# A change to a kernel

A Trainium2 kernel in raw Bass. Each change is traced through the code before it is run; then its result is given, and at the end why.

## The inputs

The reference program's inputs, by name, type and shape:

~~~text
x: float32 [6250, 64]
src: int32 [206250]
dst: int32 [206250]
edge_attr_16: float32 [206250, 16]
L0_gnn_We: float32 [2, 16, 64]
L0_gnn_be: float32 [2, 64]
L0_gnn_Wpre: float32 [2, 128, 64]
L0_gnn_bpre: float32 [2, 64]
L0_gnn_Wpost: float32 [2, 448, 64]
L0_gnn_bpost: float32 [2, 64]
L0_gnn_Wlin: float32 [2, 64, 64]
L0_gnn_blin: float32 [2, 64]
L0_gnn_gamma: float32 [2, 64]
L0_gnn_beta: float32 [2, 64]
~~~

## The kernel

This version passes the check below. Parts that the changes do not touch are left out, as marked.

~~~python
import concourse.bass as bass
from concourse import mybir
from contextlib import ExitStack
P = 128
N, F, ED, LAYERS = 6250, 64, 16, 2
E = 206250
GC = 8
COLS = -(-E // P)
NG = -(-COLS // GC)
LASTG = COLS - (NG - 1) * GC
LASTC = E - (P - 1) * COLS
SLOTS = 4
NSLOTS = 8
XSLOTS = 4
NT = -(-N // P)
NL = N - (NT - 1) * P
CHUNK = 625
NCH = E // CHUNK
ZROW = P * COLS
SW = 3 * F
NEG = GC * ED
CW = NEG + 2 * GC
BIG = 1.0e38
EPS = 1e-5
def gnn_program(nc, x, src, dst, ea, We, be, Wpre, bpre, Wpost, bpost, Wlin, blin, gamma, beta, out):
    f32, i32 = mybir.dt.float32, mybir.dt.int32
    ALU = mybir.AluOpType
    ACT = mybir.ActivationFunctionType
    AX = mybir.AxisListType
    y_dram = nc.dram_tensor("y_rows", (N, F), f32, kind="Internal").ap()
    st_dram = nc.dram_tensor("edge_states", (ZROW + 1, SW), f32, kind="Internal").ap()
    ctx = ExitStack()
    with ctx:
        def sb(name, shape, dt=f32):
            return ctx.enter_context(nc.sbuf_tensor(name, shape, dt))
        def sem(name):
            return ctx.enter_context(nc.semaphore(name))
        comb = sb("comb", [P, NG, NEG + GC])
        src_all = sb("src_all", [P, COLS], i32)
        x_all = sb("x_all", [P, NT, F])
        o_all = sb("o_all", [P, NT, F])
# ... lines 42 to 46 left out
        tsb = sb("tsb", [P, 2, 2 * P])
        xp = sb("xp", [P, XSLOTS, 2 * F])
        ident = sb("ident", [P, P])
        ones = sb("ones", [P, P])
        shiftm = sb("shiftm", [P, P])
        wrapm = sb("wrapm", [P, P])
        bdmask = sb("bdmask", [P, GC])
        bd = sb("bd", [P, LAYERS, GC * F])
        bd1 = sb("bd1", [P, LAYERS, 2 * F])
        rw = sb("rw", [P, LAYERS, 4, F])
        w64 = sb("w64", [F, LAYERS, 2, F])
        we = sb("we", [ED, LAYERS, F])
        weT = sb("weT", [F, GC, ED])
        bcol = sb("bcol", [F, LAYERS, 2])
        brow = sb("brow", [1, LAYERS, 4, F])
        wide_rows = sb("wide_rows", [P, LAYERS, 5, F])
# ... lines 63 to 84 left out
        links = sb("links", [P, 2, P])
        linkb = sb("linkb", [P, 2, P])
        before = sb("before", [P, 2, P])
# ... lines 88 to 99 left out
        wn = early[:, 0:LAYERS * 4 * F].rearrange("p (l a b) -> p l a b", l=LAYERS, a=4)
        iorow = carryT[:, 0, 0:P // 2].bitcast(mybir.dt.bfloat16)
        iorow_i = carryT[:, 1, :].bitcast(i32)
        wT = tsb[0:F, :, :].rearrange("p a b -> p (a b)").rearrange("p (a b) -> p a b", a=4)
        diag2 = tsb[:, 0, :].rearrange("p (a b) -> p a b", a=2)
        zrow = fixr[0:1, :]
        gath = rows[:, 0:SLOTS * GC * F].rearrange("p (s c) -> p s c", s=SLOTS)
        chunks = rows[:, :].bitcast(i32).rearrange("p (s c) -> p s c", s=SLOTS)
        agg = rows[:, 0:NSLOTS * SW].rearrange("p (s c) -> p s c", s=NSLOTS)
        nidx = idx[:, :, :].rearrange("p a b -> p (a b)")
        bcolw = before[0:F, :, :]
        h_ps = ctx.enter_context(nc.psum_tensor("h_ps", [P, 4, 512], f32))
        t_ps = ctx.enter_context(nc.psum_tensor("t_ps", [P, 2, 512], f32))
        o_ps = ctx.enter_context(nc.psum_tensor("o_ps", [P, 2, 512], f32))
        dst_in, src_in, x_loaded, w_in, fst_in = (sem(n) for n in (
            "dst_in", "src_in", "x_loaded", "w_in", "fst_in"))
        ea_in = [sem(f"ea_in{k}") for k in range(3)]
        zero_in, wpost_in = sem("zero_in"), sem("wpost_in")
        act_step, dve_step, pool_step = sem("act_step"), sem("dve_step"), sem("pool_step")
        first_bc, first_ready = sem("first_bc"), sem("first_ready")
        cidx_ready, chunk_counted, le_done = sem("cidx_ready"), sem("chunk_counted"), sem("le_done")
        chunk_got = [sem(f"chunk_got{s}") for s in range(SLOTS)]
        masks_ready = sem("masks_ready")
        w_col, w_t, w_tc, w_p, w_pc = sem("w_col"), sem("w_t"), sem("w_tc"), sem("w_p"), sem("w_pc")
        ends_ready, starts_ps = sem("ends_ready"), sem("starts_ps")
        onehot_ready, onehot_used = sem("onehot_ready"), sem("onehot_used")
        link_in, link_ps, logs_ready, logsum_ps = sem("link_in"), sem("link_ps"), sem("logs_ready"), sem("logsum_ps")
        x_ready, x_chunk, x_relu, x_scaled, pair_staged, pair_T, pair_Tc, pair_y, pair_yc = (sem(n) for n in (
            "x_ready", "x_chunk", "x_relu", "x_scaled", "pair_staged", "pair_T", "pair_Tc", "pair_y", "pair_yc"))
        y_stored = sem("y_stored")
        idx_staged, const_staged, ea_T, ea_Tc, h_ready, state_done = (sem(n) for n in (
            "idx_staged", "const_staged", "ea_T", "ea_Tc", "h_ready", "state_done"))
# ... lines 132 to 140 left out
        turn = sem("turn")
        res_ready, res_stored = sem("res_ready"), sem("res_stored")
        def linker(eng, s):
            n = [0]
            def link(ins):
                n[0] += 1
                ins.then_inc(s, 1)
                eng.wait_ge(s, n[0])
            return link
        def around(eng, total, slots, step, head=1, tail=1, between={}):
            full = total // slots
            for n in range(head * slots):
                step(n // slots, n % slots)
            cuts = [head, *sorted(between), full - tail]
            for i0, i1 in zip(cuts, cuts[1:]):
                if i0 in between:
                    between[i0]()
                with eng.Fori(i0, i1) as i:
                    for s in range(slots):
                        step(i, s)
            for n in range((full - tail) * slots, total):
                step(n // slots, n % slots)
        def known(i):
            return isinstance(i, int)
        def is0(i):
            return known(i) and i == 0
        def ahead(i, s, k, slots, total):
            if known(i) and slots * i + s + k >= total:
                return None
            return i + (s + k) // slots, (s + k) % slots
        def uses(layer, s, total, slots=SLOTS):
            return layer * len(range(s, total, slots))
        def ea_loads(piece):
            g0, g1 = ea_pieces[piece]
            return 16 * sum((min(g1, c // GC) > g0) + (min(g1, c // GC) < g1 and c % GC > 0) for c in (COLS, COLS, LASTC))
        def columns(i, s):
            return LASTG if known(i) and SLOTS * i + s == NG - 1 else GC
        def rows_got(l, s, i):
            short = GC - LASTG if s == (NG - 1) % SLOTS else 0
            return 16 * (GC * uses(l, s, NG) - short * l + (columns(i, s) - GC) + GC) + 16 * GC * i
        def states_after(l, i, s):
            return 3 * (COLS * l + GC * s + columns(i, s)) + 3 * GC * SLOTS * i
        PAIRS = NT // 2
        STEPS = PAIRS + 1
        ea_pieces = [(0, 64), (64, 128), (128, NG)]
        norm_chunks = [(t, min(t + 8, NT)) for t in range(0, NT, 8)]
        CH = 4
        assert NT == 2 * PAIRS + 1 and NT % NSLOTS == 1 and NCH * CHUNK == E
        def stage_pairs(eng, copy, l, before_put):
            def put(i, s):
                before_put(i, s)
                if known(i) and 2 * i + s == PAIRS:
                    copy(xp[:, s, 0:F], x_all[:, NT - 1, :]).then_inc(pair_staged, 1)
                else:
                    copy(xp[:, s, :], x_all[:, bass.ds(4 * i + 2 * s, 2), :].rearrange("p a b -> p (a b)")).then_inc(pair_staged, 1)
            def take(i, s):
                n = STEPS * l + s
                k = F if known(i) and 2 * i + s == PAIRS else P
                eng.wait_ge(pair_T, n + 1 + 2 * i)
                if l > 0 or not is0(i):
                    eng.wait_ge(pair_y, n - 1 + 2 * i)
                copy(tsb[0:k, s, 0:P], t_ps[0:k, s, 0:P]).then_inc(pair_Tc, 1)
            def first():
                put(0, 0)
                put(0, 1)
                take(0, 0)
            def step(i, s):
                if ahead(i, s, 2, 2, STEPS):
                    put(*ahead(i, s, 2, 2, STEPS))
                if ahead(i, s, 1, 2, STEPS):
                    take(*ahead(i, s, 1, 2, STEPS))
            return first, step
        block = ctx.enter_context(nc.Block())
        @block.sync
        def _(sp):
            sp.dma_start(fst[0:1, :], dst.rearrange("(c k) -> k c", k=CHUNK)[0:1, :], allow_slow_non_contiguous=True).then_inc(fst_in, 16)
            sp.wait_ge(pool_step, 4)
            cut = (P - 1) // 16 * 16
            def load_columns(tile, dram, s):
                v = dram[0:(P - 1) * COLS].rearrange("(p c) -> p c", c=COLS)
                sp.dma_start(tile[0:cut, :], v[0:cut, :]).then_inc(s, 16)
                sp.dma_start(tile[cut:P - 1, :], v[cut:P - 1, :]).then_inc(s, 16)
                sp.dma_start(tile[P - 1:P, 0:LASTC], dram[(P - 1) * COLS:E].rearrange("(p c) -> p c", p=1)).then_inc(s, 16)
            body = ea[0:(P - 1) * COLS, :].rearrange("(p c) k -> p (c k)", c=COLS)
            last = ea[(P - 1) * COLS:E, :].rearrange("(p c) k -> p (c k)", p=1)
            def load_ea(piece):
                g0, g1 = ea_pieces[piece]
                for p0, p1, v, cols in ((0, cut, body, COLS), (cut, P - 1, body, COLS), (P - 1, P, last, LASTC)):
                    q0 = 0 if v is body else P - 1
                    gf = min(g1, cols // GC)
                    if gf > g0:
                        sp.dma_start(comb[p0:p1, g0:gf, 0:NEG],
                                     v[p0 - q0:p1 - q0, g0 * NEG:gf * NEG].rearrange("p (g c) -> p g c", c=NEG)).then_inc(ea_in[piece], 16)
                    if gf < g1 and cols % GC:
                        sp.dma_start(comb[p0:p1, gf, 0:cols % GC * ED],
                                     v[p0 - q0:p1 - q0, gf * NEG:cols * ED]).then_inc(ea_in[piece], 16)
# ... lines 237 to 259 left out
            for l in range(LAYERS):
                third = (NT - 1) // 3
                for t0 in range(0, NT - 1, third):
                    sp.wait_ge(pair_yc, STEPS * l + (t0 + third) // 2)
                    sp.dma_start(y_dram[t0 * P:(t0 + third) * P, :].rearrange("(t p) f -> p t f", p=P),
                                 o_all[:, t0:t0 + third, :]).then_inc(y_stored, 16)
                sp.wait_ge(pair_yc, STEPS * (l + 1))
                sp.dma_start(y_dram[(NT - 1) * P:N, :], o_all[0:NL, NT - 1, :]).then_inc(y_stored, 16)
                def store(i, s):
                    sp.wait_ge(state_done, states_after(l, i, s))
                    c0, k = GC * SLOTS * i + GC * s, columns(i, s)
                    sp.dma_start(st_v[:, bass.ds(c0, k), :], states[:, s, 0:k, :]).then_inc(stored[s], 16)
                if l == 0:
                    sp.wait_ge(pool_step, 18)
                around(sp, NG, SLOTS, store, tail=0,
                       between={} if l else {2: lambda: load_ea(1), 9: lambda: load_ea(2)})
            sp.wait_ge(var_ps, LAYERS)
            sp.dma_start(x_all[:, 0:NT - 1, :], x[0:(NT - 1) * P, :].rearrange("(t p) f -> p t f", p=P)).then_inc(x_loaded, 16)
            sp.dma_start(x_all[0:NL, NT - 1, :], x[(NT - 1) * P:N, :]).then_inc(x_loaded, 16)
            for k, (t0, t1_) in enumerate(norm_chunks):
                sp.wait_ge(res_ready, k + 1)
                if t1_ < NT:
                    sp.dma_start(out[t0 * P:t1_ * P, :].rearrange("(t p) f -> p t f", p=P), o_all[:, t0:t1_, :]).then_inc(res_stored, 16)
                else:
                    sp.dma_start(out[t0 * P:N, :], o_all[0:NL, t0, :]).then_inc(res_stored, 16)
# ... lines 285 to 362 left out
        def _(act):
            link = linker(act, act_step)
            def stage_chunk(i, s):
                act.wait_ge(le_done, SLOTS * i + s + 1)
                act.activation(idx[:, s, 0:1], le[:, bass.ds(SLOTS * i + s, 1)], ACT.Relu, bias=minus1[:, 0:1]).then_inc(cidx_ready, 1)
            def count(i, s):
                act.wait_ge(chunk_got[s], 16 * i + 16)
                t = SLOTS * i + s
                act.activation(chunks[:, s, :].bitcast(f32), chunks[:, s, :], ACT.Sign, bias=nidh[:, bass.ds(t, 1)],
                               scale=-1.0, accum_out=sg[:, bass.ds(t, 1)]).then_inc(chunk_counted, 1)
            def chunk_step(i, s):
                count(i, s)
                if ahead(i, s, SLOTS, SLOTS, NT):
                    stage_chunk(i + 1, s)
            full, half = NT // SLOTS, NT // SLOTS // 2
            for s in range(SLOTS):
                stage_chunk(0, s)
            for s in range(SLOTS):
# ... lines 381 to 393 left out
            def edges(l):
                def stage_idx(i, s):
                    k = columns(i, s)
                    act.copy(idx[:, s, 0:k], src_all[:, bass.ds(GC * SLOTS * i + GC * s, k)]).then_inc(idx_staged, 1)
                def stage_const(i, s):
                    g = bass.ds(SLOTS * i + s, 1)
                    act.copy(stage[:, s, 0:NEG + GC], comb[:, g, :].rearrange("p o c -> p (o c)"))
                    act.activation(stage[:, s, NEG + GC:CW], comb[:, g, NEG:NEG + GC].rearrange("p o c -> p (o c)"),
                                   ACT.Copy, bias=-BIG, scale=BIG).then_inc(const_staged, 1)
                def take(i, s):
                    n = NG * l + s + SLOTS * i
                    act.wait_ge(ea_T, n + 1)
                    if l > 0 or not is0(i) or s >= 2:
                        act.wait_ge(h_ready, n - 1)
                    act.copy(eaT[:, s % 2, :], t_ps[:, s % 2, 0:P]).then_inc(ea_Tc, 1)
                for s in range(SLOTS):
                    stage_idx(0, s)
                    stage_const(0, s)
                take(0, 0)
                def step(i, s):
                    if ahead(i, s, 1, SLOTS, NG):
                        take(*ahead(i, s, 1, SLOTS, NG))
                    if ahead(i, s, SLOTS, SLOTS, NG):
                        act.wait_ge(got[s], rows_got(l, s, i))
                        stage_idx(i + 1, s)
                        act.wait_ge(state_done, states_after(l, i, s))
                        stage_const(i + 1, s)
                around(act, NG, SLOTS, step, between={} if l else {
                    g0 // SLOTS - 1: (lambda k: lambda: act.wait_ge(ea_in[k], ea_loads(k)))(k)
                    for k, (g0, _) in enumerate(ea_pieces) if k})
            def nodes(l):
                def stage_idx(i, s):
                    act.copy(nidx[:, s:s + 1], end_i[:, bass.ds(NSLOTS * i + s, 1)]).then_inc(nidx_staged, 1)
                def stage_x(i, s):
                    act.copy(xp[:, s % XSLOTS, F:2 * F], x_all[:, bass.ds(NSLOTS * i + s, 1), :].rearrange("p o c -> p (o c)")).then_inc(nx_staged, 1)
# ... lines 429 to 434 left out
                def step(i, s):
                    n = NT * l + s
                    act.wait_ge(node_T, 2 * n + 2 + 2 * NSLOTS * i)
                    if l > 0 or not is0(i) or s >= 2:
                        act.wait_ge(node_o, n - 1 + NSLOTS * i)
                    act.copy(tsb[:, s % 2, :], t_ps[:, s % 2, 0:2 * P]).then_inc(node_Tc, 1)
                    if ahead(i, s, XSLOTS, NSLOTS, NT):
                        stage_x(*ahead(i, s, XSLOTS, NSLOTS, NT))
                    if ahead(i, s, NSLOTS, NSLOTS, NT):
                        stage_idx(i + 1, s)
                around(act, NT, NSLOTS, step)
            def logs():
                act.wait_ge(onehot_used, NT)
                act.activation(small[:, 8:9], o_ps[:, 0, NT - 1:NT], ACT.Ln, bias=1.0).then_inc(act_step, 1)
                act.activation(dhi[:, 0, 0:NT - 1], o_ps[:, 0, 0:NT - 1], ACT.Ln, bias=1.0, accum_out=small[:, 9:10]).then_inc(logs_ready, 1)
                act.activation(amp[:, :], cnt[:, :], ACT.Ln, bias=1.0).then_inc(logs_ready, 1)
            def norm(l):
                for k, (t0, t1_) in enumerate(norm_chunks):
                    act.wait_ge(sq_in, 1 + len(norm_chunks) * l + k + 1)
                    act.activation(x_all[:, t0:t1_, :], o_all[:, t0:t1_, :], ACT.Square).then_inc(sq_ready, 1)
                act.wait_ge(var_in, l + 2)
                act.activation(stat[:, 2, :], stat[:, 1, :], ACT.Sqrt).then_inc(std_ready, 1)
            def project(l):
                def relu(i, s):
                    if s:
                        return
                    act.wait_ge(x_chunk, i + 1)
                    k = 1 if known(i) and CH * i == NT - 1 else CH
                    act.activation(x_all[:, bass.ds(CH * i, k), :], o_all[:, bass.ds(CH * i, k), :], ACT.Relu).then_inc(x_relu, 1)
                    act.wait_ge(x_relu, i + 1)
                    act.sem_inc(turn, 1)
                first, step = stage_pairs(act, act.copy, l, relu)
                first()
                around(act, STEPS, 2, step)
            act.wait_ge(masks_ready, 1 + (LASTG < GC))
            act.wait_ge(src_in, 48)
            act.wait_ge(ea_in[0], ea_loads(0))
            for l in range(LAYERS):
                edges(l)
# ... lines 474 to 480 left out
        def _(dve):
            link = linker(dve, dve_step)
            def wide(ap):
                return ap.unsqueeze(2).broadcast_to([P, NT, F])
# ... lines 485 to 496 left out
            def le_step(i, s):
                t = SLOTS * i + s
                if s >= 2 or not is0(i):
                    dve.wait_ge(le_done, t - 1)
                dve.tensor_scalar(o_ps[:, s % 2, 0:NCH], first_b[:, :], nid[:, bass.ds(t, 1)], None,
                                  ALU.is_le, ALU.add, accum_out=le[:, bass.ds(t, 1)]).then_inc(le_done, 1)
            around(dve, NT, SLOTS, le_step, tail=0)
            dve.wait_ge(x_loaded, 32)
            link(dve.tensor_reduce(s1[:, 0, :], o_all[:, :, :], AX.X, ALU.add))
            link(dve.tensor_scalar(s1[:, 0, :], s1[:, 0, :], 1.0 / F, None, ALU.mult))
            dve.tensor_tensor(x_all[:, :, :], o_all[:, :, :], wide(s1[:, 0, :]), ALU.subtract).then_inc(sq_in, 1)
            for l in range(LAYERS):
                dve.wait_ge(w_in, 16 * 11 * LAYERS)
                if l:
                    dve.wait_ge(w_p, 4 * l)
                dve.tensor_copy(bcolw[:, :, :], bcol[:, l, :].unsqueeze(2).broadcast_to([F, 2, P])).then_inc(w_col, 1)
                dve.wait_ge(w_t, 2 * l + 1)
                dve.tensor_copy(weT[:, :, :], h_ps[0:F, 0, 0:ED].unsqueeze(1).broadcast_to([F, GC, ED])).then_inc(w_tc, 1)
                dve.wait_ge(w_t, 2 * l + 2)
                dve.tensor_copy(wT[:, :, :], h_ps[0:F, 1, :].rearrange("p (a b) -> p a b", a=4)).then_inc(w_tc, 1)
                dve.wait_ge(w_p, 4 * l + 4)
                dve.tensor_tensor(bd[:, l, :].rearrange("p (j f) -> p j f", j=GC),
                                  h_ps[:, 2, 0:F].unsqueeze(1).broadcast_to([P, GC, F]),
                                  bdmask[:, :].unsqueeze(2).broadcast_to([P, GC, F]), ALU.mult)
                dve.tensor_copy(rw[:, l, :, :], h_ps[:, 3, 0:4 * F].rearrange("p (a b) -> p a b", a=4))
                dve.tensor_copy(wide_rows[:, l, 0:3, :], h_ps[:, 2, F:4 * F].rearrange("p (a b) -> p a b", a=3))
                dve.tensor_copy(wide_rows[:, l, 3:5, :], h_ps[:, 3, 4 * F:6 * F].rearrange("p (a b) -> p a b", a=2)).then_inc(w_pc, 1)
            dve.wait_ge(sq_ready, 1)
            link(dve.tensor_reduce(s1[:, 1, :], o_all[:, :, :], AX.X, ALU.add))
            dve.tensor_scalar(s1[:, 1, :], s1[:, 1, :], 1.0 / F, EPS, ALU.mult, ALU.add).then_inc(var_in, 1)
            dve.wait_ge(std_ready, 1)
            link(dve.reciprocal(s1[:, 3, :], s1[:, 2, :]))
            link(dve.tensor_tensor(x_all[:, :, :], x_all[:, :, :], wide(s1[:, 3, :]), ALU.mult))
            dve.tensor_scalar(x_all[:, :, :], x_all[:, :, :], 0.0, None, ALU.max).then_inc(x_ready, 1)
            def y_out(l, i, s):
                dve.wait_ge(pair_y, STEPS * l + s + 1 + 2 * i)
                k = 1 if known(i) and 2 * i + s == PAIRS else 2
                dve.tensor_tensor(o_all[:, bass.ds(4 * i + 2 * s, k), :].rearrange("p a b -> p (a b)"), o_ps[:, s, 0:k * F],
                                  wide_rows[:, l, 0:k, :].rearrange("p a b -> p (a b)"), ALU.add).then_inc(pair_yc, 1)
            dve.wait_ge(x_ready, 1)
            dve.wait_ge(w_pc, LAYERS)
            first, pair_step = stage_pairs(dve, dve.tensor_copy, 0, lambda i, s: None)
            first()
            def first_y(i, s):
                pair_step(i, s)
                y_out(0, i, s)
            around(dve, STEPS, 2, first_y)
            dve.wait_ge(dst_in, 48)
            link(dve.tensor_copy(dst_f[:, :], dst_i[:, :]))
            dve.memset(same[:, 0:1], 0.0)
# ... lines 547 to 607 left out
            def edges(l):
                def step(i, s):
                    dve.wait_ge(h_ready, NG * l + s + 1 + SLOTS * i)
                    if l > 0 or not is0(i):
                        dve.wait_ge(stored[s], 16 * uses(l, s, NG) + 16 * i)
                    for c in range(columns(i, s)):
                        n = 3 * (COLS * l + GC * s + c)
                        if l > 0 or not is0(i) or s or c:
                            dve.wait_ge(state_done, n + 3 * GC * SLOTS * i)
                        last = states[:, s, c - 1, :] if c else states[:, (s - 1) % SLOTS, GC - 1, :]
                        h = h_ps[:, s, c * F:(c + 1) * F]
                        one = stage[:, s, NEG + c:NEG + c + 1]
                        neg = stage[:, s, NEG + GC + c:NEG + GC + c + 1]
                        for k, (mask, op0, op1) in enumerate(((neg, ALU.add, ALU.max), (neg, ALU.subtract, ALU.min),
                                                              (one, ALU.mult, ALU.add))):
                            dve.scalar_tensor_tensor(out=states[:, s, c, k * F:(k + 1) * F], in0=last[:, k * F:(k + 1) * F],
                                                     scalar=mask, in1=h, op0=op0, op1=op1).then_inc(state_done, 1)
                around(dve, NG, SLOTS, step, tail=0)
                dve.wait_ge(tail_T, 2 * l + 2)
                dve.tensor_tensor(before[:, 0, 1:P], t_ps[:, 0, 0:P - 1], linkb[:, 0, 1:P], ALU.add)
                link(dve.tensor_tensor(before[0:F, 1, 1:P], t_ps[0:F, 0, P:2 * P - 1], links[0:F, 0, 1:P], ALU.mult))
                dve.tensor_tensor_scan(carryT[0:F, 0, :], linkb[0:F, 1, :], before[0:F, 0, :], -BIG, ALU.add, ALU.max)
                dve.tensor_tensor_scan(carryT[F:P, 0, :], linkb[F:P, 1, :], before[F:P, 0, :], BIG, ALU.add, ALU.min)
                dve.tensor_tensor_scan(carryT[0:F, 1, :], links[0:F, 1, :], before[0:F, 1, :], 0.0, ALU.mult, ALU.add).then_inc(carry_T, 1)
                dve.wait_ge(carry_back, 2 * l + 2)
                dve.wait_ge(fix_got, 16 * (l + 1))
                dve.tensor_tensor(fixr[:, 0:F], fixr[:, 0:F], t_ps[:, 1, 0:F], ALU.max)
                dve.tensor_tensor(fixr[:, F:2 * F], fixr[:, F:2 * F], t_ps[:, 1, F:2 * F], ALU.min)
                dve.tensor_tensor(fixr[:, 2 * F:SW], fixr[:, 2 * F:SW], t_ps[:, 1, 2 * F:SW], ALU.add).then_inc(fix_ready, 1)
# ... lines 637 to 651 left out
                def step(i, s):
                    if ahead(i, s, 2, NSLOTS, NT):
                        mean(*ahead(i, s, 2, NSLOTS, NT))
                    output(i, s)
# ... lines 656 to 658 left out
            def norm(l, last):
# ... lines 660 to 662 left out
                def rows_of(ap, k):
                    return ap.unsqueeze(1).broadcast_to([P, k, F])
# ... lines 665 to 679 left out
                        dve.scalar_tensor_tensor(out=o, in0=o, scalar=0.0, in1=x_all[:, t0:t1_, :],
                                                 op0=ALU.max, op1=ALU.add).then_inc(res_ready, 1)
                    return
                def scale(i):
                    k = 1 if known(i) and CH * i == NT - 1 else CH
                    o = o_all[:, bass.ds(CH * i, k), :]
                    dve.tensor_tensor(o, o, rows_of(stat[:, 3, :], k), ALU.mult).then_inc(x_scaled, 1)
                    dve.wait_ge(x_scaled, i + 1)
                    dve.tensor_tensor(o, o, rows_of(wide_rows[:, l, 4, :], k), ALU.add).then_inc(x_chunk, 1)
                def step(i, s):
                    if s == 0 and not (known(i) and CH * (i + 2) >= NT):
                        scale(i + 2)
                    y_out(l + 1, i, s)
                scale(0)
                scale(1)
                around(dve, STEPS, 2, step, tail=2)
            for l in range(LAYERS):
                edges(l)
                if l == 0:
# ... lines 699 to 702 left out
        def _(pe):
            pe.wait_ge(first_bc, 2)
            pe.matmul(o_ps[:, 0, 0:NCH], ones[0:1, :], fstf[0:1, :], start=True, stop=True).then_inc(first_ready, 1)
            pe.wait_ge(pool_step, 16)
            small_loads, row_loads = 11 * LAYERS, 7
            pe.wait_ge(dve_step, 1)
            for l in range(LAYERS):
                pe.wait_ge(w_in, 16 * small_loads)
                pe.wait_ge(wpost_in, 16 * row_loads * LAYERS)
                if l:
                    pe.wait_ge(w_pc, l)
                pe.transpose(h_ps[0:F, 0, 0:ED], we[:, l, :], ident[0:ED, 0:ED]).then_inc(w_t, 1)
                for k in range(4):
                    t = pe.transpose(h_ps[0:F, 1, k * P:(k + 1) * P], wn[:, l, k, :], ident[:, :])
                t.then_inc(w_t, 1)
                pe.wait_ge(w_tc, 2 * l + 2)
                pe.matmul(h_ps[:, 2, 0:F], weT[:, :, :].rearrange("p a b -> p (a b)"), w64[:, l, 0, :], start=True, stop=True).then_inc(w_p, 1)
                for k in range(4):
                    m = pe.matmul(h_ps[:, 3, k * F:(k + 1) * F], wT[:, k, :], w64[:, l, 1, :], start=True, stop=True)
                m.then_inc(w_p, 1)
                pe.wait_ge(w_col, l + 1)
                for k, j in enumerate((0, 0, 1)):
                    to = h_ps[:, 2, (k + 1) * F:(k + 2) * F]
                    pe.matmul(to, bcolw[:, j, :], w64[:, l, j, :], start=True, stop=False)
                    m = pe.matmul(to, ones[0:1, :], brow[0:1, l, j, :], start=False, stop=True)
                m.then_inc(w_p, 1)
                pe.matmul(h_ps[:, 3, 4 * F:6 * F], ones[0:1, :], brow[0:1, l, 2:4, :].rearrange("p a b -> p (a b)"), start=True, stop=True).then_inc(w_p, 1)
            def project(l):
                def turn(i, s):
                    n = STEPS * l + s
                    pe.wait_ge(pair_staged, n + 1 + 2 * i)
                    if not is0(i) or l:
                        pe.wait_ge(pair_Tc, n - 1 + 2 * i)
                    if known(i) and 2 * i + s == PAIRS:
                        pe.transpose(t_ps[0:F, s, 0:P], xp[:, s, 0:F], ident[:, :]).then_inc(pair_T, 1)
                    else:
                        pe.transpose(t_ps[:, s, 0:P], xp[:, s, :], ident[:, :]).then_inc(pair_T, 1)
                def step(i, s):
                    n = STEPS * l + s
                    if ahead(i, s, 1, 2, STEPS):
                        turn(*ahead(i, s, 1, 2, STEPS))
                    pe.wait_ge(pair_Tc, n + 1 + 2 * i)
                    if not is0(i) or l:
                        pe.wait_ge(pair_yc, n - 1 + 2 * i)
                    k = F if known(i) and 2 * i + s == PAIRS else P
                    pe.matmul(o_ps[:, s, 0:k], tsb[0:k, s, 0:P], bd1[0:k, l, 0:k], start=True, stop=True).then_inc(pair_y, 1)
                turn(0, 0)
                around(pe, STEPS, 2, step)
            pe.wait_ge(w_pc, LAYERS)
            pe.wait_ge(le_done, NT)
            project(0)
            pe.wait_ge(pair_yc, PAIRS + 1)
            pe.wait_ge(link_in, 1)
            pe.matmul(o_ps[:, 1, 0:2], shiftm[:, :], small[:, 0:2], start=True, stop=True).then_inc(link_ps, 1)
            pe.wait_ge(link_in, 2)
            pe.matmul(o_ps[:, 1, 0:2 * P], ones[:, :], diag2[:, :, :].rearrange("p a b -> p (a b)"), start=True, stop=True).then_inc(link_ps, 1)
            pe.wait_ge(ends_ready, 1)
            pe.matmul(o_ps[:, 1, 0:NT], shiftm[:, :], ends[:, :], start=True, stop=False)
# ... lines 761 to 769 left out
            def log_sum():
                pe.wait_ge(logs_ready, 2)
                pe.wait_ge(act_step, 1)
                pe.matmul(o_ps[:, 1, 0:1], ones[0:NL, :], small[0:NL, 8:9], start=True, stop=True)
                pe.matmul(o_ps[:, 1, 1:2], ones[:, :], small[:, 9:10], start=True, stop=True).then_inc(logsum_ps, 1)
            def edges(l):
                def turn(i, s):
                    n = NG * l + s + SLOTS * i
                    pe.wait_ge(const_staged, n + 1)
                    if l > 0 or not is0(i) or s >= 2:
                        pe.wait_ge(ea_Tc, n - 1)
                    pe.transpose(t_ps[:, s % 2, 0:P], stage[:, s, 0:NEG], ident[:, :]).then_inc(ea_T, 1)
                turn(0, 0)
                def step(i, s):
                    if ahead(i, s, 1, SLOTS, NG):
                        turn(*ahead(i, s, 1, SLOTS, NG))
                    pe.wait_ge(ea_Tc, NG * l + s + 1 + SLOTS * i)
                    if not is0(i) or l:
                        if is0(i):
                            pe.wait_ge(state_done, 3 * COLS * l)
                        else:
                            pe.wait_ge(state_done, 3 * (COLS * l + GC * (s + 1)) + 3 * GC * SLOTS * (i - 1))
                    pe.matmul(h_ps[:, s, :], eaT[:, s % 2, :], bd[:, l, :], start=True, stop=False)
                    pe.wait_ge(got[s], rows_got(l, s, i))
                    pe.matmul(h_ps[:, s, :], ident[:, :], gath[:, s, :], start=False, stop=True).then_inc(h_ready, 1)
                around(pe, NG, SLOTS, step)
                tail = states[:, (NG - 1) % SLOTS, LASTG - 1, :]
                pe.wait_ge(state_done, 3 * COLS * (l + 1))
                pe.wait_ge(ea_Tc, NG * (l + 1))
                pe.transpose(t_ps[:, 0, 0:P], tail[:, 0:P], ident[:, :]).then_inc(tail_T, 1)
                pe.transpose(t_ps[0:F, 0, P:2 * P], tail[:, P:SW], ident[:, :]).then_inc(tail_T, 1)
                pe.wait_ge(carry_T, l + 1)
                pe.transpose(t_ps[:, 1, 0:P], carryT[:, 0, :], ident[:, :]).then_inc(carry_back, 1)
                pe.transpose(t_ps[:, 1, P:P + F], carryT[0:F, 1, :], ident[0:F, 0:F]).then_inc(carry_back, 1)
            def sum_tiles(bank, tile, t0, start):
                if known(t0) and t0 == NT - 1:
                    return pe.matmul(h_ps[:, bank, 0:F], ones[0:NL, :], tile[0:NL, NT - 1, :], start=start, stop=True)
                return pe.matmul(h_ps[:, bank, :], ones[:, :], tile[:, bass.ds(t0, 8), :].rearrange("p a b -> p (a b)"), start=start, stop=False)
            def nodes(l):
                def turn(i, s):
                    n = NT * l + s
                    pe.wait_ge(mean_ready, n + 1 + NSLOTS * i)
                    pe.wait_ge(nx_staged, n + 1 + NSLOTS * i)
                    if not is0(i) or l or s >= 2:
                        pe.wait_ge(node_Tc, n - 1 + NSLOTS * i)
                    if is0(i) and s < 2:
                        pe.wait_ge(fix_ready, l + 1)
                    pe.transpose(t_ps[:, s % 2, 0:P], agg[:, s, 0:P], ident[:, :]).then_inc(node_T, 1)
                    pe.transpose(t_ps[:, s % 2, P:2 * P], xp[:, s % XSLOTS, :], ident[:, :]).then_inc(node_T, 1)
                def step(i, s):
                    n = NT * l + s
                    if ahead(i, s, 1, NSLOTS, NT):
                        turn(*ahead(i, s, 1, NSLOTS, NT))
                    pe.wait_ge(node_Tc, n + 1 + NSLOTS * i)
                    if not is0(i) or l or s >= 2:
                        pe.wait_ge(node_done, 2 * n - 2 + 2 * NSLOTS * i)
                    pe.matmul(o_ps[:, s % 2, 0:P], tsb[:, s % 2, 0:P], rw[:, l, 0:2, :].rearrange("p a b -> p (a b)"), start=True, stop=False)
                    pe.matmul(o_ps[:, s % 2, 0:P], tsb[:, s % 2, P:2 * P], rw[:, l, 2:4, :].rearrange("p a b -> p (a b)"), start=False, stop=True).then_inc(node_o, 1)
                    if s == 3 and not is0(i):
                        pe.wait_ge(node_done, 2 * NT * l + 2 * NSLOTS * i)
                        sum_tiles(0, o_all, NSLOTS * (i - 1), known(i) and i == 1)
# ... lines 831 to 835 left out
            def squares(l):
                for k, (t0, t1_) in enumerate(norm_chunks):
                    pe.wait_ge(sq_ready, 1 + len(norm_chunks) * l + k + 1)
                    m = sum_tiles(1, x_all, t0, k == 0)
                m.then_inc(var_ps, 1)
# ... lines 841 to 848 left out
_INS = ["x", "src", "dst", "edge_attr_16", "L0_gnn_We", "L0_gnn_be", "L0_gnn_Wpre", "L0_gnn_bpre", "L0_gnn_Wpost",
        "L0_gnn_bpost", "L0_gnn_Wlin", "L0_gnn_blin", "L0_gnn_gamma", "L0_gnn_beta"]
def kernel(**inputs):
# ... lines 852 to 857 left out
    for name in _INS:
        a = _np.ascontiguousarray(inputs[name])
        arrays[f"in_{name}"] = a
        args.append(nc.dram_tensor(f"in_{name}", a.shape, _mybir.dt.from_np(a.dtype), kind="ExternalInput").ap())
    out = nc.dram_tensor("out_0", (N, F), _mybir.dt.float32, kind="ExternalOutput").ap()
# ... lines 863 to 866 left out
~~~

## The check

Each version is built for the chip and then run in the instruction-level simulator with its race detector on. The run must end, and the outputs must be finite and agree with the reference within bounds. A version can fail by a data race, a semaphore race, a deadlock, NaN or inf, wrong values, a read of memory that it has not written, or a refusal by the build. The simulator fills memory that was never written with NaN and refuses most reads of bytes that still belong to an earlier tile. The race detector takes semaphore waits and drains, with what follows from them, as order. Queue order serves between TensorE's matmuls and transposes, except in the row-tile case below; on another engine it does not order a compute instruction's write after an earlier compute instruction's read, whatever the distance. It also counts as data races, when nothing orders them, two engines on one PSUM bank and 32-partition quadrant, reads included; two matmuls from different row tiles of one tiling mode into one bank and quadrant; and two Pool instructions in which different Q7 cores both read or both write the same 16 partitions, the cores being counted from each operand's start partition. A wait on an engine's compute instruction covers its earlier compute instructions. Most reads of SBUF or PSUM bytes last written under another tensor's name are refused, padding included.

## Change 1, to the kernel above

~~~diff
--- before.py
+++ after.py
@@ -11,6 +11,7 @@
 LASTC = E - (P - 1) * COLS
 SLOTS = 4
 NSLOTS = 8
+PSLOTS = 4
 XSLOTS = 4
 NT = -(-N // P)
 NL = N - (NT - 1) * P
@@ -56,7 +57,6 @@
         rw = sb("rw", [P, LAYERS, 4, F])
         w64 = sb("w64", [F, LAYERS, 2, F])
         we = sb("we", [ED, LAYERS, F])
-        weT = sb("weT", [F, GC, ED])
         bcol = sb("bcol", [F, LAYERS, 2])
         brow = sb("brow", [1, LAYERS, 4, F])
         wide_rows = sb("wide_rows", [P, LAYERS, 5, F])
@@ -100,27 +100,29 @@
         wn = early[:, 0:LAYERS * 4 * F].rearrange("p (l a b) -> p l a b", l=LAYERS, a=4)
         iorow = carryT[:, 0, 0:P // 2].bitcast(mybir.dt.bfloat16)
         iorow_i = carryT[:, 1, :].bitcast(i32)
-        wT = tsb[0:F, :, :].rearrange("p a b -> p (a b)").rearrange("p (a b) -> p a b", a=4)
+        tsb4 = tsb[:, :, :].rearrange("p a b -> p (a b)").rearrange("p (a b) -> p a b", a=PSLOTS)
+        wT = [tsb4[0:F, :, :], xp[0:F, :, :]]
+        weT = [linkb[0:F, l, :].rearrange("p (a b) -> p a b", a=GC) for l in range(LAYERS)]
+        bcolw = [before[0:F, :, :], links[0:F, :, :]]
         diag2 = tsb[:, 0, :].rearrange("p (a b) -> p a b", a=2)
         zrow = fixr[0:1, :]
         gath = rows[:, 0:SLOTS * GC * F].rearrange("p (s c) -> p s c", s=SLOTS)
         chunks = rows[:, :].bitcast(i32).rearrange("p (s c) -> p s c", s=SLOTS)
         agg = rows[:, 0:NSLOTS * SW].rearrange("p (s c) -> p s c", s=NSLOTS)
         nidx = idx[:, :, :].rearrange("p a b -> p (a b)")
-        bcolw = before[0:F, :, :]
         h_ps = ctx.enter_context(nc.psum_tensor("h_ps", [P, 4, 512], f32))
         t_ps = ctx.enter_context(nc.psum_tensor("t_ps", [P, 2, 512], f32))
         o_ps = ctx.enter_context(nc.psum_tensor("o_ps", [P, 2, 512], f32))
         dst_in, src_in, x_loaded, w_in, fst_in = (sem(n) for n in (
             "dst_in", "src_in", "x_loaded", "w_in", "fst_in"))
-        ea_in = [sem(f"ea_in{k}") for k in range(3)]
+        ea_in = [sem(f"ea_in{k}") for k in range(4)]
         zero_in, wpost_in = sem("zero_in"), sem("wpost_in")
         act_step, dve_step, pool_step = sem("act_step"), sem("dve_step"), sem("pool_step")
         first_bc, first_ready = sem("first_bc"), sem("first_ready")
         cidx_ready, chunk_counted, le_done = sem("cidx_ready"), sem("chunk_counted"), sem("le_done")
         chunk_got = [sem(f"chunk_got{s}") for s in range(SLOTS)]
         masks_ready = sem("masks_ready")
-        w_col, w_t, w_tc, w_p, w_pc = sem("w_col"), sem("w_t"), sem("w_tc"), sem("w_p"), sem("w_pc")
+        w_t, w_tc, w_p, w_pc = sem("w_t"), sem("w_tc"), sem("w_p"), sem("w_pc")
         ends_ready, starts_ps = sem("ends_ready"), sem("starts_ps")
         onehot_ready, onehot_used = sem("onehot_ready"), sem("onehot_used")
         link_in, link_ps, logs_ready, logsum_ps = sem("link_in"), sem("link_ps"), sem("logs_ready"), sem("logsum_ps")
@@ -151,7 +153,7 @@
             full = total // slots
             for n in range(head * slots):
                 step(n // slots, n % slots)
-            cuts = [head, *sorted(between), full - tail]
+            cuts = [*sorted({head, *between}), full - tail]
             for i0, i1 in zip(cuts, cuts[1:]):
                 if i0 in between:
                     between[i0]()
@@ -182,33 +184,36 @@
             return 3 * (COLS * l + GC * s + columns(i, s)) + 3 * GC * SLOTS * i
         PAIRS = NT // 2
         STEPS = PAIRS + 1
-        ea_pieces = [(0, 64), (64, 128), (128, NG)]
+        ea_pieces = [(0, 16), (16, 64), (64, 128), (128, NG)]
         norm_chunks = [(t, min(t + 8, NT)) for t in range(0, NT, 8)]
         CH = 4
+        w_banks = [(2, 3), (0, 1)]
+        y_ps = [o_ps[:, 0, :], o_ps[:, 1, :], t_ps[:, 0, :], t_ps[:, 1, :]]
         assert NT == 2 * PAIRS + 1 and NT % NSLOTS == 1 and NCH * CHUNK == E
         def stage_pairs(eng, copy, l, before_put):
             def put(i, s):
                 before_put(i, s)
-                if known(i) and 2 * i + s == PAIRS:
+                if known(i) and PSLOTS * i + s == PAIRS:
                     copy(xp[:, s, 0:F], x_all[:, NT - 1, :]).then_inc(pair_staged, 1)
                 else:
-                    copy(xp[:, s, :], x_all[:, bass.ds(4 * i + 2 * s, 2), :].rearrange("p a b -> p (a b)")).then_inc(pair_staged, 1)
+                    copy(xp[:, s, :], x_all[:, bass.ds(2 * PSLOTS * i + 2 * s, 2), :].rearrange("p a b -> p (a b)")).then_inc(pair_staged, 1)
             def take(i, s):
                 n = STEPS * l + s
-                k = F if known(i) and 2 * i + s == PAIRS else P
-                eng.wait_ge(pair_T, n + 1 + 2 * i)
+                k = F if known(i) and PSLOTS * i + s == PAIRS else P
+                eng.wait_ge(pair_T, n + 1 + PSLOTS * i)
                 if l > 0 or not is0(i):
-                    eng.wait_ge(pair_y, n - 1 + 2 * i)
-                copy(tsb[0:k, s, 0:P], t_ps[0:k, s, 0:P]).then_inc(pair_Tc, 1)
+                    eng.wait_ge(pair_y, n + 1 - PSLOTS + PSLOTS * i)
+                copy(tsb4[0:k, s, :], h_ps[0:k, s, 0:P]).then_inc(pair_Tc, 1)
             def first():
-                put(0, 0)
-                put(0, 1)
+                for s in range(PSLOTS):
+                    put(0, s)
                 take(0, 0)
+                take(0, 1)
             def step(i, s):
-                if ahead(i, s, 2, 2, STEPS):
-                    put(*ahead(i, s, 2, 2, STEPS))
-                if ahead(i, s, 1, 2, STEPS):
-                    take(*ahead(i, s, 1, 2, STEPS))
+                if ahead(i, s, PSLOTS, PSLOTS, STEPS):
+                    put(i + 1, s)
+                if ahead(i, s, 2, PSLOTS, STEPS):
+                    take(*ahead(i, s, 2, PSLOTS, STEPS))
             return first, step
         block = ctx.enter_context(nc.Block())
         @block.sync
@@ -272,7 +277,7 @@
                 if l == 0:
                     sp.wait_ge(pool_step, 18)
                 around(sp, NG, SLOTS, store, tail=0,
-                       between={} if l else {2: lambda: load_ea(1), 9: lambda: load_ea(2)})
+                       between={} if l else {1: lambda: load_ea(1), 6: lambda: load_ea(2), 14: lambda: load_ea(3)})
             sp.wait_ge(var_ps, LAYERS)
             sp.dma_start(x_all[:, 0:NT - 1, :], x[0:(NT - 1) * P, :].rearrange("(t p) f -> p t f", p=P)).then_inc(x_loaded, 16)
             sp.dma_start(x_all[0:NL, NT - 1, :], x[(NT - 1) * P:N, :]).then_inc(x_loaded, 16)
@@ -374,7 +379,7 @@
                 count(i, s)
                 if ahead(i, s, SLOTS, SLOTS, NT):
                     stage_chunk(i + 1, s)
-            full, half = NT // SLOTS, NT // SLOTS // 2
+            full, half = NT // SLOTS, 5
             for s in range(SLOTS):
                 stage_chunk(0, s)
             for s in range(SLOTS):
@@ -456,16 +461,18 @@
                 act.activation(stat[:, 2, :], stat[:, 1, :], ACT.Sqrt).then_inc(std_ready, 1)
             def project(l):
                 def relu(i, s):
-                    if s:
+                    if s % 2:
                         return
-                    act.wait_ge(x_chunk, i + 1)
-                    k = 1 if known(i) and CH * i == NT - 1 else CH
-                    act.activation(x_all[:, bass.ds(CH * i, k), :], o_all[:, bass.ds(CH * i, k), :], ACT.Relu).then_inc(x_relu, 1)
-                    act.wait_ge(x_relu, i + 1)
+                    c = 2 * i + s // 2
+                    act.wait_ge(x_chunk, c + 1)
+                    k = 1 if known(c) and CH * c == NT - 1 else CH
+                    tiles = bass.ds(2 * PSLOTS * i + 2 * s, k)
+                    act.activation(x_all[:, tiles, :], o_all[:, tiles, :], ACT.Relu).then_inc(x_relu, 1)
+                    act.wait_ge(x_relu, c + 1)
                     act.sem_inc(turn, 1)
                 first, step = stage_pairs(act, act.copy, l, relu)
                 first()
-                around(act, STEPS, 2, step)
+                around(act, STEPS, PSLOTS, step)
             act.wait_ge(masks_ready, 1 + (LASTG < GC))
             act.wait_ge(src_in, 48)
             act.wait_ge(ea_in[0], ea_loads(0))
@@ -505,22 +512,12 @@
             link(dve.tensor_reduce(s1[:, 0, :], o_all[:, :, :], AX.X, ALU.add))
             link(dve.tensor_scalar(s1[:, 0, :], s1[:, 0, :], 1.0 / F, None, ALU.mult))
             dve.tensor_tensor(x_all[:, :, :], o_all[:, :, :], wide(s1[:, 0, :]), ALU.subtract).then_inc(sq_in, 1)
-            for l in range(LAYERS):
-                dve.wait_ge(w_in, 16 * 11 * LAYERS)
-                if l:
-                    dve.wait_ge(w_p, 4 * l)
-                dve.tensor_copy(bcolw[:, :, :], bcol[:, l, :].unsqueeze(2).broadcast_to([F, 2, P])).then_inc(w_col, 1)
-                dve.wait_ge(w_t, 2 * l + 1)
-                dve.tensor_copy(weT[:, :, :], h_ps[0:F, 0, 0:ED].unsqueeze(1).broadcast_to([F, GC, ED])).then_inc(w_tc, 1)
-                dve.wait_ge(w_t, 2 * l + 2)
-                dve.tensor_copy(wT[:, :, :], h_ps[0:F, 1, :].rearrange("p (a b) -> p a b", a=4)).then_inc(w_tc, 1)
-                dve.wait_ge(w_p, 4 * l + 4)
-                dve.tensor_tensor(bd[:, l, :].rearrange("p (j f) -> p j f", j=GC),
-                                  h_ps[:, 2, 0:F].unsqueeze(1).broadcast_to([P, GC, F]),
-                                  bdmask[:, :].unsqueeze(2).broadcast_to([P, GC, F]), ALU.mult)
-                dve.tensor_copy(rw[:, l, :, :], h_ps[:, 3, 0:4 * F].rearrange("p (a b) -> p a b", a=4))
-                dve.tensor_copy(wide_rows[:, l, 0:3, :], h_ps[:, 2, F:4 * F].rearrange("p (a b) -> p a b", a=3))
-                dve.tensor_copy(wide_rows[:, l, 3:5, :], h_ps[:, 3, 4 * F:6 * F].rearrange("p (a b) -> p a b", a=2)).then_inc(w_pc, 1)
+            dve.wait_ge(w_in, 16 * 11 * LAYERS)
+            for l in range(LAYERS):
+                dve.tensor_copy(bcolw[l], bcol[:, l, :].unsqueeze(2).broadcast_to([F, 2, P]))
+                dve.wait_ge(w_t, l + 1)
+                dve.tensor_copy(weT[l], t_ps[0:F, l, 0:ED].unsqueeze(1).broadcast_to([F, GC, ED]))
+                dve.tensor_copy(wT[l], h_ps[0:F, l, :].rearrange("p (a b) -> p a b", a=4)).then_inc(w_tc, 1)
             dve.wait_ge(sq_ready, 1)
             link(dve.tensor_reduce(s1[:, 1, :], o_all[:, :, :], AX.X, ALU.add))
             dve.tensor_scalar(s1[:, 1, :], s1[:, 1, :], 1.0 / F, EPS, ALU.mult, ALU.add).then_inc(var_in, 1)
@@ -528,10 +525,19 @@
             link(dve.reciprocal(s1[:, 3, :], s1[:, 2, :]))
             link(dve.tensor_tensor(x_all[:, :, :], x_all[:, :, :], wide(s1[:, 3, :]), ALU.mult))
             dve.tensor_scalar(x_all[:, :, :], x_all[:, :, :], 0.0, None, ALU.max).then_inc(x_ready, 1)
+            for l in range(LAYERS):
+                a, b = w_banks[l]
+                dve.wait_ge(w_p, l + 1)
+                dve.tensor_tensor(bd[:, l, :].rearrange("p (j f) -> p j f", j=GC),
+                                  h_ps[:, a, 0:F].unsqueeze(1).broadcast_to([P, GC, F]),
+                                  bdmask[:, :].unsqueeze(2).broadcast_to([P, GC, F]), ALU.mult)
+                dve.tensor_copy(rw[:, l, :, :], h_ps[:, b, 0:4 * F].rearrange("p (a b) -> p a b", a=4))
+                dve.tensor_copy(wide_rows[:, l, 0:3, :], h_ps[:, a, F:4 * F].rearrange("p (a b) -> p a b", a=3))
+                dve.tensor_copy(wide_rows[:, l, 3:5, :], h_ps[:, b, 4 * F:6 * F].rearrange("p (a b) -> p a b", a=2)).then_inc(w_pc, 1)
             def y_out(l, i, s):
-                dve.wait_ge(pair_y, STEPS * l + s + 1 + 2 * i)
-                k = 1 if known(i) and 2 * i + s == PAIRS else 2
-                dve.tensor_tensor(o_all[:, bass.ds(4 * i + 2 * s, k), :].rearrange("p a b -> p (a b)"), o_ps[:, s, 0:k * F],
+                dve.wait_ge(pair_y, STEPS * l + s + 1 + PSLOTS * i)
+                k = 1 if known(i) and PSLOTS * i + s == PAIRS else 2
+                dve.tensor_tensor(o_all[:, bass.ds(2 * PSLOTS * i + 2 * s, k), :].rearrange("p a b -> p (a b)"), y_ps[s][:, 0:k * F],
                                   wide_rows[:, l, 0:k, :].rearrange("p a b -> p (a b)"), ALU.add).then_inc(pair_yc, 1)
             dve.wait_ge(x_ready, 1)
             dve.wait_ge(w_pc, LAYERS)
@@ -540,7 +546,7 @@
             def first_y(i, s):
                 pair_step(i, s)
                 y_out(0, i, s)
-            around(dve, STEPS, 2, first_y)
+            around(dve, STEPS, PSLOTS, first_y)
             dve.wait_ge(dst_in, 48)
             link(dve.tensor_copy(dst_f[:, :], dst_i[:, :]))
             dve.memset(same[:, 0:1], 0.0)
@@ -680,19 +686,21 @@
                         dve.scalar_tensor_tensor(out=o, in0=o, scalar=0.0, in1=x_all[:, t0:t1_, :],
                                                  op0=ALU.max, op1=ALU.add).then_inc(res_ready, 1)
                     return
-                def scale(i):
-                    k = 1 if known(i) and CH * i == NT - 1 else CH
-                    o = o_all[:, bass.ds(CH * i, k), :]
+                def scale(i, s):
+                    c = 2 * i + s // 2
+                    k = 1 if known(c) and CH * c == NT - 1 else CH
+                    o = o_all[:, bass.ds(2 * PSLOTS * i + 2 * s, k), :]
                     dve.tensor_tensor(o, o, rows_of(stat[:, 3, :], k), ALU.mult).then_inc(x_scaled, 1)
-                    dve.wait_ge(x_scaled, i + 1)
+                    dve.wait_ge(x_scaled, c + 1)
                     dve.tensor_tensor(o, o, rows_of(wide_rows[:, l, 4, :], k), ALU.add).then_inc(x_chunk, 1)
                 def step(i, s):
-                    if s == 0 and not (known(i) and CH * (i + 2) >= NT):
-                        scale(i + 2)
+                    if s % 2 == 0 and ahead(i, s, 6, PSLOTS, STEPS):
+                        scale(*ahead(i, s, 6, PSLOTS, STEPS))
                     y_out(l + 1, i, s)
-                scale(0)
-                scale(1)
-                around(dve, STEPS, 2, step, tail=2)
+                scale(0, 0)
+                scale(0, 2)
+                scale(1, 0)
+                around(dve, STEPS, PSLOTS, step, tail=2)
             for l in range(LAYERS):
                 edges(l)
                 if l == 0:
@@ -706,48 +714,44 @@
             pe.wait_ge(pool_step, 16)
             small_loads, row_loads = 11 * LAYERS, 7
             pe.wait_ge(dve_step, 1)
-            for l in range(LAYERS):
-                pe.wait_ge(w_in, 16 * small_loads)
-                pe.wait_ge(wpost_in, 16 * row_loads * LAYERS)
-                if l:
-                    pe.wait_ge(w_pc, l)
-                pe.transpose(h_ps[0:F, 0, 0:ED], we[:, l, :], ident[0:ED, 0:ED]).then_inc(w_t, 1)
+            pe.wait_ge(w_in, 16 * small_loads)
+            pe.wait_ge(wpost_in, 16 * row_loads * LAYERS)
+            for l in range(LAYERS):
+                pe.transpose(t_ps[0:F, l, 0:ED], we[:, l, :], ident[0:ED, 0:ED])
                 for k in range(4):
-                    t = pe.transpose(h_ps[0:F, 1, k * P:(k + 1) * P], wn[:, l, k, :], ident[:, :])
+                    t = pe.transpose(h_ps[0:F, l, k * P:(k + 1) * P], wn[:, l, k, :], ident[:, :])
                 t.then_inc(w_t, 1)
-                pe.wait_ge(w_tc, 2 * l + 2)
-                pe.matmul(h_ps[:, 2, 0:F], weT[:, :, :].rearrange("p a b -> p (a b)"), w64[:, l, 0, :], start=True, stop=True).then_inc(w_p, 1)
+            pe.wait_ge(w_tc, LAYERS)
+            for l in range(LAYERS):
+                a, b = w_banks[l]
+                pe.matmul(h_ps[:, a, 0:F], weT[l].rearrange("p a b -> p (a b)"), w64[:, l, 0, :], start=True, stop=True)
                 for k in range(4):
-                    m = pe.matmul(h_ps[:, 3, k * F:(k + 1) * F], wT[:, k, :], w64[:, l, 1, :], start=True, stop=True)
-                m.then_inc(w_p, 1)
-                pe.wait_ge(w_col, l + 1)
+                    pe.matmul(h_ps[:, b, k * F:(k + 1) * F], wT[l][:, k, :], w64[:, l, 1, :], start=True, stop=True)
                 for k, j in enumerate((0, 0, 1)):
-                    to = h_ps[:, 2, (k + 1) * F:(k + 2) * F]
-                    pe.matmul(to, bcolw[:, j, :], w64[:, l, j, :], start=True, stop=False)
-                    m = pe.matmul(to, ones[0:1, :], brow[0:1, l, j, :], start=False, stop=True)
-                m.then_inc(w_p, 1)
-                pe.matmul(h_ps[:, 3, 4 * F:6 * F], ones[0:1, :], brow[0:1, l, 2:4, :].rearrange("p a b -> p (a b)"), start=True, stop=True).then_inc(w_p, 1)
+                    to = h_ps[:, a, (k + 1) * F:(k + 2) * F]
+                    pe.matmul(to, bcolw[l][:, j, :], w64[:, l, j, :], start=True, stop=False)
+                    pe.matmul(to, ones[0:1, :], brow[0:1, l, j, :], start=False, stop=True)
+                pe.matmul(h_ps[:, b, 4 * F:6 * F], ones[0:1, :], brow[0:1, l, 2:4, :].rearrange("p a b -> p (a b)"), start=True, stop=True).then_inc(w_p, 1)
             def project(l):
                 def turn(i, s):
                     n = STEPS * l + s
-                    pe.wait_ge(pair_staged, n + 1 + 2 * i)
+                    pe.wait_ge(pair_staged, n + 1 + PSLOTS * i)
                     if not is0(i) or l:
-                        pe.wait_ge(pair_Tc, n - 1 + 2 * i)
-                    if known(i) and 2 * i + s == PAIRS:
-                        pe.transpose(t_ps[0:F, s, 0:P], xp[:, s, 0:F], ident[:, :]).then_inc(pair_T, 1)
-                    else:
-                        pe.transpose(t_ps[:, s, 0:P], xp[:, s, :], ident[:, :]).then_inc(pair_T, 1)
+                        pe.wait_ge(pair_Tc, n + 1 - PSLOTS + PSLOTS * i)
+                    k = F if known(i) and PSLOTS * i + s == PAIRS else P
+                    pe.transpose(h_ps[0:k, s, 0:P], xp[:, s, 0:k], ident[:, :]).then_inc(pair_T, 1)
                 def step(i, s):
                     n = STEPS * l + s
-                    if ahead(i, s, 1, 2, STEPS):
-                        turn(*ahead(i, s, 1, 2, STEPS))
-                    pe.wait_ge(pair_Tc, n + 1 + 2 * i)
+                    if ahead(i, s, 2, PSLOTS, STEPS):
+                        turn(*ahead(i, s, 2, PSLOTS, STEPS))
+                    pe.wait_ge(pair_Tc, n + 1 + PSLOTS * i)
                     if not is0(i) or l:
-                        pe.wait_ge(pair_yc, n - 1 + 2 * i)
-                    k = F if known(i) and 2 * i + s == PAIRS else P
-                    pe.matmul(o_ps[:, s, 0:k], tsb[0:k, s, 0:P], bd1[0:k, l, 0:k], start=True, stop=True).then_inc(pair_y, 1)
+                        pe.wait_ge(pair_yc, n + 1 - PSLOTS + PSLOTS * i)
+                    k = F if known(i) and PSLOTS * i + s == PAIRS else P
+                    pe.matmul(y_ps[s][:, 0:k], tsb4[0:k, s, :], bd1[0:k, l, 0:k], start=True, stop=True).then_inc(pair_y, 1)
                 turn(0, 0)
-                around(pe, STEPS, 2, step)
+                turn(0, 1)
+                around(pe, STEPS, PSLOTS, step)
             pe.wait_ge(w_pc, LAYERS)
             pe.wait_ge(le_done, NT)
             project(0)
~~~

### Trace

1. Hunks in order, with NT=49, PAIRS=24, STEPS=25, COLS=1612, NG=202.
- `PSLOTS = 4` is added and the `weT` buffer removed.
- `wT`, `weT` and `bcolw` become lists over `tsb`/`xp`, `linkb` and `before`/`links`. `tsb4` views `tsb` as [P,4,128].
- `ea_in` grows to four semaphores and `w_col` goes away.
- `around` merges `head` into the cuts, and `ea_pieces` has four entries.
- `y_ps` names four product banks: o_ps 0, o_ps 1, t_ps 0, t_ps 1.
- `stage_pairs` uses four slots, with transposes now in `h_ps[:, s]`.
- SP's `between` becomes {1, 6, 14}, and the `half` constant of the chunk loop becomes 5.
- ACT `relu` and DVE `scale` are re-indexed.
- DVE and PE weight preparation runs both layers at once, using t_ps and h_ps banks.
- PE `project` runs two steps ahead over four slots.

2. Weight preparation: are the PSUM banks safe? PE transposes `we` into t_ps bank l and `wn` into h_ps bank l, then increments `w_t`. DVE waits `w_t >= l+1`, copies, and increments `w_tc` on its last copy of the layer, which also covers the preceding `bcolw[l]` and `weT[l]` copies. PE then does `pe.wait_ge(w_tc, LAYERS)` before its products. Layer 0 fills banks 2 and 3. Layer 1 fills 0 and 1, which DVE has finished reading by then. DVE waits `w_p >= l+1` before evacuating. The removed `w_col` wait is replaced by that same `w_tc` wait.

3. Do the aliased weights survive until read? `wT[1]` is in `xp` and `wT[0]` in `tsb`. The first `put` on DVE follows its `w_p` waits, so PE's reads of both are complete. `linkb`, `links` and `before` are written here by DVE before PE reads them. Their later printed DVE uses follow the same waits. Shapes hold: `weT[l]` is [64, 8, 16] from 128 floats, and `wT[1]` is [64, 4, 128].

4. `around` and the edge pieces. SP's cuts are 1, 6, 14, 50, so piece 1 is issued before group trip 1. ACT's cuts are 1, 3, 15, 31, 49, with waits at 3, 15 and 31. At trip 3, ACT stages groups 16 to 19, which are in piece 1. SP needs only trip 0's states to reach its trip 1, so there is no cycle. Pieces 2 and 3, issued at 6 and 14, precede 15 and 31.

5. Pair pipeline slots. For step m, `turn` waits `pair_Tc >= m-3`, so copy m-4 has left h_ps bank m%4. `take` waits `pair_y >= m-3`, so tsb4 slot m%4 is free. `put` for m+4 follows `take` m, which waited `pair_T >= m+1`, so xp is free. The product waits `pair_yc >= m-3`. First trip: steps 0 and 1 are turned beforehand. Middle trip: at m=10, turn 12 waits 9. Last: step 24 is i=6, s=0, with k=64 in `turn`, `take`, the matmul and `y_out`.

6. Layer 1 normalization order: does `scale` stay ahead? Chunks 0, 1 and 2 are scaled first. At step 0 it issues ahead 6, giving (1,2), chunk 3. ACT needs chunk 3 at step 2's put. The final chunk 12 is issued at step 18 with c=12 known and k=1. No circular wait appears.

7. What follows project(0) with t_ps now holding products? PE has `pe.wait_ge(pair_yc, PAIRS + 1)`, which is 25, so every `y_out` of layer 0 has finished reading t_ps before later PE work.

8. What follows project(1)? The last product, step 24, has n=25 and i=6. Its `pe.wait_ge(pair_yc, n + 1 - PSLOTS + PSLOTS * i)` is 25+1-4+24 = 46, which is 21 of layer 1's 25. That covers steps 0 to 20. Steps 22 (t_ps bank 0) and 23 (t_ps bank 1) are still unconfirmed. DVE reads them in `y_out` through `y_ps[s][:, 0:k * F]`.

9. Layer 1's PE `edges` starts with `turn(0, 0)`: `pe.wait_ge(const_staged, n + 1)` is 203, and `pe.wait_ge(ea_Tc, n - 1)` is 201, satisfied by layer 0. It then transposes into `t_ps[:, 0, 0:P]`. `step(0, 0)` issues `turn(0, 1)` into bank 1 before reaching `got[0]`.

10. Could `const_staged` carry DVE's reads? ACT's `edges` opens with `stage_idx(0, s)` and `stage_const(0, s)`, with no wait inside. Before it, ACT's project waited for x_chunk 13, issued at DVE step 18 before `y_out` 18, thus covering reads only through 17. Its `take` of step 24 waits `pair_y`, a PE count. Neither reaches `y_out` 22 or 23.

11. Could the store and gather path order it? It does: `pair_yc` 50 on SP leads toward `y_stored`, and `got[s]` is the gather's count. But `pe.wait_ge(got[s], ...)` stands after both transposes. Before the change `y_out` read only o_ps, which `edges` never writes, so no such wait was needed. PE's driver loop and part of ACT's are left out. The diff adds nothing in either, though an older unseen wait there could close this.

12. Is it a hazard by the rules? PE writes t_ps banks 0 and 1 while DVE may still read the same banks and quadrants. The Trainium skill's PSUM page says two engines on one bank and quadrant collide and must be semaphore-guarded. It is also a write after an unordered read of the same columns.

13. Remaining places. project(1)'s h_ps transposes follow `pair_staged`, which follows DVE's normalization, so the earlier sums are read. Layer 1's edge products into h_ps follow the awaited `pair_Tc`. Chunk code using `half` is partly left out.

14. Weighing: the startup and pipeline places close on printed waits. The fault expected first is at the end of layer 1's projection: transposes into t_ps 0 and 1 unordered against `y_out` 22 and 23. The forecast is a data race, with the left-out driver lines as the main doubt.

Verdict before the run: it fails with a data race (chance of passing: 14 in 100).

### Result

The version failed with a data race.

~~~text
PsumBankConflict: PSUM bank conflict (core 0): PE WRITE(t_ps) and the earlier DVE READ(t_ps) both use PSUM bank 4, partitions 0-31, and nothing orders them: the earlier instruction is DVE instruction #5353 and engine PE is only synchronized with DVE instructions through #5351.
Prior Instruction I-4628 : DVE TensorTensor wait:S[pair_y]>=48 out=[dt.float32@o_all_set+2816:[[3136, 128], [1, 128]]] in=[dt.float32@t_ps_set:[[1024, 128], [1, 128]], dt.float32@wide_rows_set+320:[[640, 128], [1, 128]]] op=AluOpType.add  update:S[pair_yc]++1
Current Instruction I-6322 :  PE Matmult wait:S[ea_Tc]>=201 out=[dt.float32@t_ps_set:[[1024, 128], [1, 128]]] in=[dt.float32@ident_set:[[128, 128], [1, 128]], dt.float32@stage_set:[[576, 128], [1, 128]]] start_tensor_calc=True stop_tensor_calc=True is_transpose=True tile_size=(128, 128) tile_position=(0, 0)  update:S[ea_T]++1
~~~

## Trying a fix

Step 8 found it. DVE's `wait:S[pair_y]>=48` is `y_out` 22 of layer 1 reading t_ps bank 0, PSUM bank 4. PE's wait for 46 reaches #5351, not #5353. Moving products into t_ps set it off; `project` must end on the full `pair_yc`, covering bank 1 too.

~~~diff
--- before.py
+++ after.py
@@ -753,4 +753,5 @@
                 turn(0, 1)
                 around(pe, STEPS, PSLOTS, step)
+                pe.wait_ge(pair_yc, STEPS * (l + 1))
             pe.wait_ge(w_pc, LAYERS)
             pe.wait_ge(le_done, NT)
~~~

After `project(1)` PE waits for `pair_yc` 50, so `y_out` 21 to 24 have finished before `edges` transposes into either t_ps bank. All the products are issued before the wait, and those `y_out` calls need only them, so no cycle arises. For layer 0 the count is 25, the one already awaited afterwards. The remaining risk is a later fault in layer 1 that the stop hid, or one in the left-out lines; neither shows in the printed waits. Chance of passing: 90 in 100.

The patched version passed the check.

The run bears the cause out: only this wait was added, and the check then finds no fault. It does not show that the message's pair was the only one, since the same wait also orders the pair on bank 1. The patched version was not run on a chip. The patch cures it. At the end of `project(0)` it repeats the wait for 25 that follows. After `project(1)`, 49 would cover both `t_ps` banks; 50 also holds the transposes for `y_out` 24, which reads `o_ps`, and gives up that overlap. The printed code shows no other place to mend.

## Why change 1 failed

Before the change `y_out` read `o_ps`, which the printed `edges` never writes, and in the projection `t_ps` was read only by the copies that `pair_Tc` counts.

The check's bank rule decides. The Trainium skill's PSUM page agrees: engines meeting on one bank and quadrant raise an error and can return wrong data. Nothing in the failing version's order prevents that on a chip (not run there).

The trace in hindsight. Steps 8 and 9 decided it, and both hold.

Step 5's `k=64` holds for `y_out` only as a width: there `k` is 1, and it reads `k * F`, 64 columns.

Step 11 kept a doubt about the left-out driver lines and ACT code; the message settles that no wait there orders this pair. Step 14 also named step 23 against the transpose into bank 1, which step 9 gives as `turn(0, 1)`. The message does not report that pair; by the printed waits it is equally unordered in the failing version, and the wait in the patched version stands ahead of it too.

To carry over. When a ring of PSUM slots gains banks that the next phase also writes, compute how far the producer's last lagged wait reaches, and check that the next phase's first writes wait for the remaining readers.
